# Moving the layer-norm inverse square root from the Vector engine to GpSimd, with a new placement of norm, routing, projection and maxima work in the step scripts

A Trainium2 kernel in raw Bass, reviewed for correctness before it was run.

## The reference

~~~python
import numpy as np
import jax
import jax.numpy as jnp
def _softmax(x, axis=-1):
    return jax.nn.softmax(x, axis=axis)
def _gelu(x):
    return jax.nn.gelu(x, approximate=True)
def _silu(x):
    return jax.nn.silu(x)
def _sigmoid(x):
    return jax.nn.sigmoid(x)
def _layernorm(x, axis=-1, eps=1e-05):
    m = jnp.mean(x, axis=axis, keepdims=True)
    v = jnp.var(x, axis=axis, keepdims=True)
    return (x - m) / jnp.sqrt(v + eps)
def _scatter_add(tgt, idx, src, axis=0):
    return tgt.at[idx].add(src)
def _segment_sum(src, seg, n):
    return jax.ops.segment_sum(src, seg, n)
kernel_name = 'mk_prb_d2_jaxref_r8_cee307'
def setup_inputs(seed: int=0):
    np.random.seed(seed)
    _w = jnp.asarray
    def _L0_attn_setup():
        import jax, jax.numpy as jnp
        import numpy as np
        DIM = 128
        N_HEADS = 16
        HEAD_DIM = DIM // N_HEADS
        D_LATENT = 32
        B, T = (1, 512)
        key = jax.random.key(seed)
        ks = jax.random.split(key, 6)
        s = 0.02
        return {'x': jax.random.normal(ks[0], (B, T, DIM), dtype=jnp.float32), 'W_DKV': jax.random.normal(ks[1], (DIM, D_LATENT), dtype=jnp.float32) * s, 'W_UK': jax.random.normal(ks[2], (D_LATENT, DIM), dtype=jnp.float32) * s, 'W_UV': jax.random.normal(ks[3], (D_LATENT, DIM), dtype=jnp.float32) * s, 'W_UQ': jax.random.normal(ks[4], (DIM, DIM), dtype=jnp.float32) * s, 'W_O': jax.random.normal(ks[5], (DIM, DIM), dtype=jnp.float32) * s}
    _L0_attn_in = _L0_attn_setup()
    def _L0_ffn_setup():
        import jax, jax.numpy as jnp
        import numpy as np
        BLOCK = 16
        _GRID = jnp.array([0.0, 0.5, 1.0, 1.5, 2.0, 3.0, 4.0, 6.0], dtype=jnp.float32)
        _MID = jnp.array([0.25, 0.75, 1.25, 1.75, 2.5, 3.5, 5.0], dtype=jnp.float32)
        def fp4_quant_dequant(x):
            shape = x.shape
            xb = x.reshape(shape[:-1] + (shape[-1] // BLOCK, BLOCK))
            scale = jnp.max(jnp.abs(xb), axis=-1, keepdims=True) / 6.0
            scale = jnp.maximum(scale, jnp.float32(1e-12))
            xn = xb / scale
            idx = jnp.searchsorted(_MID, jnp.abs(xn))
            q = _GRID[idx] * jnp.sign(xn) * scale
            return q.reshape(shape)
        def fp4_linear(x, w):
            xq = fp4_quant_dequant(x)
            wq = fp4_quant_dequant(w)
            return jnp.einsum('bsk,nk->bsn', xq, wq)
        key = jax.random.key(seed)
        k1, k2, k3, k4 = jax.random.split(key, 4)
        H, I = (128, 352)
        x = jax.random.normal(k1, (4, 512, H), dtype=jnp.float32)
        w_gate = jax.random.normal(k2, (I, H), dtype=jnp.float32) * 0.02
        w_up = jax.random.normal(k3, (I, H), dtype=jnp.float32) * 0.02
        w_down = jax.random.normal(k4, (H, I), dtype=jnp.float32) * 0.02
        return {'x': x, 'w_gate': w_gate, 'w_up': w_up, 'w_down': w_down}
    _L0_ffn_in = _L0_ffn_setup()
    def _L1_attn_setup():
        import jax, jax.numpy as jnp
        import numpy as np
        D_MODEL = 128
        NHEAD = 16
        HEAD_DIM = D_MODEL // NHEAD
        SCALE = float(np.sqrt(HEAD_DIM))
        key = jax.random.key(seed)
        ks = jax.random.split(key, 6)
        B, T = (2, 256)
        x = jax.random.normal(ks[0], (B, T, D_MODEL), dtype=jnp.float32)
        s = 1.0 / np.sqrt(D_MODEL)
        qkv_w = jax.random.uniform(ks[1], (3 * D_MODEL, D_MODEL), jnp.float32, -s, s)
        qkv_b = jax.random.uniform(ks[2], (3 * D_MODEL,), jnp.float32, -s, s)
        out_w = jax.random.uniform(ks[3], (D_MODEL, D_MODEL), jnp.float32, -s, s)
        out_b = jax.random.uniform(ks[4], (D_MODEL,), jnp.float32, -s, s)
        decay_alpha = jnp.full((NHEAD,), 0.1, dtype=jnp.float32)
        return {'x': x, 'qkv_w': qkv_w, 'qkv_b': qkv_b, 'out_w': out_w, 'out_b': out_b, 'decay_alpha': decay_alpha}
    _L1_attn_in = _L1_attn_setup()
    def _L1_ffn_setup():
        import jax, jax.numpy as jnp
        import numpy as np
        E, D, H = (32, 128, 128)
        TOP_K = 2
        key = jax.random.key(seed)
        k0, k1, k2, k3 = jax.random.split(key, 4)
        x = jax.random.normal(k0, (2, 256, D), dtype=jnp.float32)
        Wg = jax.random.normal(k1, (D, E), dtype=jnp.float32) * 0.02
        W1 = jax.random.normal(k2, (E, D, H), dtype=jnp.float32) * 0.02
        b1 = jnp.zeros((E, H), dtype=jnp.float32)
        W2 = jax.random.normal(k3, (E, H, D), dtype=jnp.float32) * 0.02
        b2 = jnp.zeros((E, D), dtype=jnp.float32)
        return {'x': x, 'Wg': Wg, 'W1': W1, 'b1': b1, 'W2': W2, 'b2': b2}
    _L1_ffn_in = _L1_ffn_setup()
    _d = {'L0_attn_x': _L0_attn_in['x'], 'L0_attn_W_DKV': _L0_attn_in['W_DKV'], 'L0_attn_W_UK': _L0_attn_in['W_UK'], 'L0_attn_W_UV': _L0_attn_in['W_UV'], 'L0_attn_W_UQ': _L0_attn_in['W_UQ'], 'L0_attn_W_O': _L0_attn_in['W_O'], 'L0_ffn_w_gate': _L0_ffn_in['w_gate'], 'L0_ffn_w_up': _L0_ffn_in['w_up'], 'L0_ffn_w_down': _L0_ffn_in['w_down'], 'L1_attn_qkv_w': _L1_attn_in['qkv_w'], 'L1_attn_qkv_b': _L1_attn_in['qkv_b'], 'L1_attn_out_w': _L1_attn_in['out_w'], 'L1_attn_out_b': _L1_attn_in['out_b'], 'L1_attn_decay_alpha': _L1_attn_in['decay_alpha'], 'L1_ffn_Wg': _L1_ffn_in['Wg'], 'L1_ffn_W1': _L1_ffn_in['W1'], 'L1_ffn_b1': _L1_ffn_in['b1'], 'L1_ffn_W2': _L1_ffn_in['W2'], 'L1_ffn_b2': _L1_ffn_in['b2']}
    _x0 = _d['L0_attn_x']
    _d['L0_attn_x'] = jax.random.normal(jax.random.fold_in(jax.random.key(seed), 1), (8, 512, 128), dtype=_x0.dtype)
    del _x0
    return _d
def reference(L0_attn_x, L0_attn_W_DKV, L0_attn_W_UK, L0_attn_W_UV, L0_attn_W_UQ, L0_attn_W_O, L0_ffn_w_gate, L0_ffn_w_up, L0_ffn_w_down, L1_attn_qkv_w, L1_attn_qkv_b, L1_attn_out_w, L1_attn_out_b, L1_attn_decay_alpha, L1_ffn_Wg, L1_ffn_W1, L1_ffn_b1, L1_ffn_W2, L1_ffn_b2):
    def _L0_attn_ref(x, W_DKV, W_UK, W_UV, W_UQ, W_O):
        import jax, jax.numpy as jnp
        import numpy as np
        DIM = 128
        N_HEADS = 16
        HEAD_DIM = DIM // N_HEADS
        D_LATENT = 32
        B, T = (1, 512)
        b, t, d = x.shape
        h, hd = (N_HEADS, HEAD_DIM)
        c_kv = x @ W_DKV
        k = (c_kv @ W_UK).reshape(b, t, h, hd)
        v = (c_kv @ W_UV).reshape(b, t, h, hd)
        q = (x @ W_UQ).reshape(b, t, h, hd)
        scale = 1.0 / jnp.sqrt(jnp.asarray(hd, x.dtype))
        scores = jnp.einsum('bqhd,bkhd->bhqk', q, k) * scale
        causal = jnp.tril(jnp.ones((t, t), dtype=bool))
        scores = jnp.where(causal, scores, jnp.asarray(-jnp.inf, scores.dtype))
        probs = jax.nn.softmax(scores, axis=-1)
        ctx = jnp.einsum('bhqk,bkhd->bqhd', probs, v).reshape(b, t, d)
        return ctx @ W_O
    def _L0_ffn_ref(x, w_gate, w_up, w_down):
        import jax, jax.numpy as jnp
        import numpy as np
        BLOCK = 16
        _GRID = jnp.array([0.0, 0.5, 1.0, 1.5, 2.0, 3.0, 4.0, 6.0], dtype=jnp.float32)
        _MID = jnp.array([0.25, 0.75, 1.25, 1.75, 2.5, 3.5, 5.0], dtype=jnp.float32)
        def fp4_quant_dequant(x):
            shape = x.shape
            xb = x.reshape(shape[:-1] + (shape[-1] // BLOCK, BLOCK))
            scale = jnp.max(jnp.abs(xb), axis=-1, keepdims=True) / 6.0
            scale = jnp.maximum(scale, jnp.float32(1e-12))
            xn = xb / scale
            idx = jnp.searchsorted(_MID, jnp.abs(xn))
            q = _GRID[idx] * jnp.sign(xn) * scale
            return q.reshape(shape)
        def fp4_linear(x, w):
            xq = fp4_quant_dequant(x)
            wq = fp4_quant_dequant(w)
            return jnp.einsum('bsk,nk->bsn', xq, wq)
        gate = fp4_linear(x, w_gate)
        y = fp4_linear(x, w_up)
        h = jax.nn.silu(gate) * y
        return fp4_linear(h, w_down)
    def _L1_attn_ref(x, qkv_w, qkv_b, out_w, out_b, decay_alpha):
        import jax, jax.numpy as jnp
        import numpy as np
        D_MODEL = 128
        NHEAD = 16
        HEAD_DIM = D_MODEL // NHEAD
        SCALE = float(np.sqrt(HEAD_DIM))
        B, T, D = x.shape
        qkv = x @ qkv_w.T + qkv_b
        qkv = qkv.reshape(B, T, 3, NHEAD, HEAD_DIM).transpose(2, 0, 3, 1, 4)
        q, k, v = (qkv[0], qkv[1], qkv[2])
        logits = jnp.einsum('bhqd,bhkd->bhqk', q, k) / SCALE
        pos = jnp.arange(T, dtype=jnp.float32)
        dist = jnp.abs(pos[None, :] - pos[:, None])
        alpha = jax.nn.softplus(decay_alpha)
        logits = logits - alpha[:, None, None] * dist[None]
        attn = jax.nn.softmax(logits, axis=-1)
        out = jnp.einsum('bhqk,bhkd->bhqd', attn, v)
        out = out.transpose(0, 2, 1, 3).reshape(B, T, D)
        out = out @ out_w.T + out_b
        return out
    def _L1_ffn_ref(x, Wg, W1, b1, W2, b2):
        import jax, jax.numpy as jnp
        import numpy as np
        E, D, H = (32, 128, 128)
        TOP_K = 2
        orig_shape = x.shape
        xf = x.reshape(-1, x.shape[-1])
        scores = jax.nn.softmax(xf @ Wg, axis=-1)
        top_w, top_idx = jax.lax.top_k(scores, TOP_K)
        top_w = jax.nn.softmax(top_w, axis=-1)
        combine = jnp.sum(jax.nn.one_hot(top_idx, E, dtype=xf.dtype) * top_w[..., None], axis=1)
        hdn = jax.nn.gelu(jnp.einsum('td,edh->eth', xf, W1) + b1[:, None, :], approximate=False)
        y_e = jnp.einsum('eth,ehd->etd', hdn, W2) + b2[:, None, :]
        y = jnp.einsum('etd,te->td', y_e, combine)
        return y.reshape(orig_shape)
    x = L0_attn_x
    xn = _layernorm(x, axis=-1)
    x = x + _L0_attn_ref(xn, L0_attn_W_DKV, L0_attn_W_UK, L0_attn_W_UV, L0_attn_W_UQ, L0_attn_W_O) + _L0_ffn_ref(xn, L0_ffn_w_gate, L0_ffn_w_up, L0_ffn_w_down)
    xn = _layernorm(x, axis=-1)
    x = x + _L1_attn_ref(xn, L1_attn_qkv_w, L1_attn_qkv_b, L1_attn_out_w, L1_attn_out_b, L1_attn_decay_alpha) + _L1_ffn_ref(xn, L1_ffn_Wg, L1_ffn_W1, L1_ffn_b1, L1_ffn_W2, L1_ffn_b2)
    return x
_drawn_inputs = setup_inputs
def setup_inputs(seed=0):
    import zlib
    import numpy as np
    out = dict(_drawn_inputs(seed))
    spreads = {'L1_attn_decay_alpha': (0.10000000149011612, 0.6),
     'L1_ffn_b1': (0.0, 0.8),
     'L1_ffn_b2': (0.0, 0.1)}
    factors = {'L0_attn_W_DKV': 8.0,
     'L0_attn_W_UK': 8.0,
     'L0_attn_W_UV': 8.0,
     'L0_attn_W_UQ': 8.0,
     'L0_attn_W_O': 8.0,
     'L0_ffn_w_gate': 4.307,
     'L0_ffn_w_up': 4.183,
     'L0_ffn_w_down': 4.118,
     'L1_ffn_W1': 3.053,
     'L1_ffn_W2': 2.758,
     'L1_attn_qkv_b': 3.832}
    for name, (base, spread) in spreads.items():
        noise = np.random.default_rng([zlib.crc32(name.encode()), seed]).standard_normal(out[name].shape)
        drawn = base * np.exp(spread * noise) if base else spread * noise
        out[name] = jnp.asarray(drawn.astype(out[name].dtype))
    for name, factor in factors.items():
        out[name] = (out[name] * factor).astype(out[name].dtype)
    return out
~~~

## The kernel before

This version passed the check below.

Parts that the change does not touch are left out, as marked.

~~~python
from contextlib import ExitStack
import numpy as np
import concourse.bass as bass
from concourse import mybir
F32 = mybir.dt.float32
BF16 = mybir.dt.bfloat16
I32 = mybir.dt.int32
ALU = mybir.AluOpType
ACT = mybir.ActivationFunctionType
AX = mybir.AxisListType.X
P = 128
D = 128
SEQS = 8
T = 512
NT = T // P
TILES = SEQS * NT
HEADS = 16
HD = D // HEADS
LATENT = 32
FF = 352
FFC = 3
BLK = 16
EXPERTS = 32
SLOT_TILES = 96
HALF = HEADS // 2
PAIRS = HALF // 2
GROUP = 4
STEP_GROUPS = 3
LAYER_HALVES = 2 * SEQS
HALVES = 2 * LAYER_HALVES
STEPS = HALVES + 2
SCATTER_STEPS = range(LAYER_HALVES + 4, LAYER_HALVES + 8)
EXPERT_STEPS = range(LAYER_HALVES + 8, LAYER_HALVES + 16)
assert SLOT_TILES == STEP_GROUPS * GROUP * len(EXPERT_STEPS)
ROW = D + 1
NO_TOKEN = 2 * TILES * P
EPS = 1e-5
SCALE = float(1.0 / np.sqrt(np.float32(HD)))
Q_PARTS = (0, 0, 0, 1, 1, 2)
K_PARTS = (0, 1, 2, 0, 1, 0)
PRODUCT_ROWS = len(Q_PARTS) * HD
BIAS_ROWS = 2 * 2 * 3
MAX_ROW = PRODUCT_ROWS + BIAS_ROWS
ROWS = MAX_ROW + 3
A_ROWS = MAX_ROW
HEAD_ROWS = 64
assert ROWS <= HEAD_ROWS
NEG = -1e30
ROUND = 1.5 * 2.0 ** 23
def score_units(layer):
    a, b = [], []
    if layer == 1:
        a = [(i, [2 * p, 2 * p + 1]) for p in range(PAIRS) for i in range(NT)]
        b = [(kt, [2 * p, 2 * p + 1]) for kt in range(NT) for p in range(PAIRS)]
    else:
        heads_at_once = {1: 8, 2: 4, 3: 2, 4: 2}
        for i in reversed(range(NT)):
            n = heads_at_once[i + 1]
            a += [(i, list(range(h, h + n))) for h in range(0, HALF, n)]
        for kt in range(NT):
            n = heads_at_once[NT - kt]
            b += [(kt, list(range(h, h + n))) for h in range(0, HALF, n)]
    return a, b
PV_LAG = 1
RING = 4
BANK_PAIRS = 3
def value_groups(layer):
    units = score_units(layer)[1]
    groups, heads = [], 4
    for m, (kt, hs) in enumerate(units):
        if heads >= 4:
            groups.append([])
            heads = 0
        groups[-1].append(m)
        heads += len(hs)
    assert heads >= 4
    return groups
def projections(layer):
    return ["C", "Q", "K"] if layer == 0 else ["Q", "K"]
def layer_of(half):
    return half // LAYER_HALVES
def finished(k):
    return (k - 4) // 2 if k % 2 == 0 else 2 * SEQS - 1
def routing_steps():
    at = {k: [] for k in range(STEPS)}
    for b in range(SEQS):
        k = 2 * b + 4
        if k < LAYER_HALVES:
            at[k] += [(9, ("LS", b))]
            at[k + 1] += [(3, ("RS", b)), (4, ("LN", b)), (6, ("XT", b)), (8, ("LG", b)), (9, ("R0", b))]
            at[k + 2] += [(2, ("R1", b)), (3, ("R2", b)), (4, ("R3", b)), (6, ("R4", b)), (8, ("R5", b)), (10, ("RN", b))]
            at[k + 3] += [(1, ("R6", b)), (2, ("R7", b))]
        else:
            at[k] += [(6, ("LS", b)), (7, ("RS", b)), (9, ("LN", b)), (11, ("XT", b)), (13, ("LG", b))]
            at[k + 1] += [(s, ("R%d" % j, b)) for j, s in enumerate((3, 4, 5, 6, 7, 8, 11, 12))] + [(10, ("RN", b))]
    return at
def script(k):
    units_a = list(range(len(score_units(layer_of(k))[0]))) if k < HALVES else []
    units_b = list(range(len(score_units(layer_of(k - 2))[1]))) if k >= 2 else []
    out = []
    if k == 0:
        out += [("PJ", p) for p in projections(0)]
    n_slots = len(units_a) or 16
    wide = n_slots == 16
    side = list(routing_steps()[k])
    if 1 <= k <= HALVES:
        side += [(0, ("MS", 0)), (2, ("MT", 0))]
    if k % 2 == 0:
        if k >= 4:
            side += [(1, ("OT", 1)), (3, ("ONT", 0)), (5, ("WO", 0))]
        if k < HALVES:
            side.append((12 if k in EXPERT_STEPS else 8 if wide else 7, ("V", 0)))
        if k // 2 + 1 < 2 * SEQS:
            layer = (k // 2 + 1) // SEQS
            at = {"C": 4, "Q": 6, "K": 8} if layer == 0 else {"Q": 7, "K": 9 if wide else 8}
            side += [(at[p], ("PN", p)) for p in projections(layer)]
    elif k >= 3:
        side.append((1, ("OT", 0)))
    if k == LAYER_HALVES + 3:
        side += [(12, ("F", 0)), (13, ("TE", 0)), (14, ("F", 1)), (15, ("F", 2))]
    if k in SCATTER_STEPS[1:3]:
        first = 4 * (k - SCATTER_STEPS[1])
        at = range(4, 12) if k % 2 else (4, 6, 10, 11, 12, 13, 14, 15)
        side += list(zip(at, [(what, b) for b in range(first, first + 4) for what in ("CT", "CB")]))
    if k in EXPERT_STEPS:
        at = (4, 6, 8, 10, 11, 11, 13, 14, 15) if k % 2 == 0 else (3, 4, 5, 8, 9, 9, 12, 13, 14)
        side += list(zip(at, [(what, e) for what in ("EX", "EH", "EY") for e in range(STEP_GROUPS)]))
    done_b = 0
    groups = value_groups(layer_of(k - 2)) if units_b else []
    due = 0
    for s in range(n_slots):
        here = [what for at, what in side if at == s]
        upto = len(units_b) * (s + 1) // n_slots
        while done_b < upto:
            out.append(("B", done_b))
            done_b += 1
        if s in units_a and ("A", s) not in out:
            out.append(("A", s))
        while due < len(groups) and done_b > groups[due][-1] + PV_LAG:
            out.append(("PV", due))
            due += 1
        if ("EH", 1) in here:
# ... lines 143 to 145 left out
    if units_b:
        out += [("PV", m) for m in range(due, len(groups))]
        out.append(("OC", 0))
    if k == STEPS - 1:
        out += [("OT", 1), ("ONT", 0), ("WO", 0)]
    return out
class Counts:
    def __init__(self, per_step):
        self.c = [0]
        for n in per_step:
            self.c.append(self.c[-1] + n)
    def at(self, k):
        return self.c[k]
ROUTE = tuple("R%d" % j for j in range(8))
MISC = ("PJ", "PN", "V", "MT", "OT", "ONT", "WO", "EX", "EH", "EY", "XT", "LG", "RN", "TE", "CT", "CB")
class Net:
# ... lines 162 to 164 left out
    def sb(self, name, shape, dt=F32, ctx=None):
        return (ctx or self.ctx).enter_context(self.nc.sbuf_tensor(name, shape, dt))
    def pb(self, name, shape, dt=F32, ctx=None):
        return (ctx or self.ctx).enter_context(self.nc.psum_tensor(name, shape, dt))
    def sem(self, name, ctx=None):
        return (ctx or self.ctx).enter_context(self.nc.semaphore(name))
    def dram(self, name, shape, dt=F32):
        return self.nc.dram_tensor(name, shape, dt, kind="Internal").ap()
def allocate_constants(n):
# ... lines 174 to 187 left out
    n.slot_tile = n.sb("slot_tile", [SLOT_TILES, 1])
    n.row_id = n.sb("row_id", [P, 2, TILES], I32)
    n.mean = n.sb("mean", [P, TILES])
    n.rstd = n.sb("rstd", [P, TILES])
    n.alpha_parts = n.sb("alpha_parts", [P, 3, HEADS // 2 + 1])
    n.Q = n.sb("Q", [P, 4, PAIRS, T], BF16)
# ... lines 194 to 220 left out
def load_stack(n, sp, half):
    t = half % 2
    for s, dst in enumerate((n.Q, n.K)):
        src = n.scr[half // 2 % 2, s, HALF * t:HALF * (t + 1)].rearrange("(q two) r t -> two r q t", two=2)
        for b in range(2):
            sp.dma_start(dst[HEAD_ROWS * b:HEAD_ROWS * b + PRODUCT_ROWS, half % 4], src[b]).then_inc(n.stack_loaded[half % 4], 16)
def split_in_three(n, pool, f, parts3, base, done):
    pool.tensor_tensor(f, f, parts3[0], ALU.subtract).then_inc(n.split_step, 1)
    pool.wait_ge(n.split_step, base + 1)
    pool.tensor_tensor(parts3[1], f, n.zeros[0:f.shape[0], :], ALU.add).then_inc(n.split_step, 1)
    pool.wait_ge(n.split_step, base + 2)
    pool.tensor_tensor(parts3[2], f, parts3[1], ALU.subtract).then_inc(done, 1)
QUANT_STEPS = 7
UP = 2.0 ** 64
OVER_TWO = 0x20800000
HALVES_AT_TWO = 0x0B400000
HALVES_UP = 1.5 * 2.0 ** -42
def quant_scales(dve, v, am, sc, rs, sem, base):
    dve.tensor_reduce(am, v, AX, ALU.max, apply_absolute_value=True).then_inc(sem, 1)
    dve.wait_ge(sem, base + 1)
    dve.tensor_scalar(sc, am, float(np.float32(1.0 / 6.0)) * UP, float(np.float32(1e-12)) * UP, ALU.mult, ALU.max).then_inc(sem, 1)
    dve.wait_ge(sem, base + 2)
    dve.reciprocal(rs, sc).then_inc(sem, 1)
def quant_grid(dve, v, rs, x, unit, sem, base):
    dve.wait_ge(sem, base + 3)
    dve.tensor_tensor(blocks(x), blocks(v), bc(rs, BLK), ALU.mult).then_inc(sem, 1)
    dve.wait_ge(sem, base + 4)
    dve.tensor_scalar(unit.bitcast(I32), x.bitcast(I32), OVER_TWO, HALVES_AT_TWO, ALU.bitwise_and, ALU.bitwise_or
                      ).then_inc(sem, 1)
    dve.wait_ge(sem, base + 5)
# ... lines 251 to 264 left out
def first_layer_ffn(n):
    nc, I = n.nc, n.ins
    HW = NT * FF
    A = HEADS // 2 + 1
    W = 2 * FFC * D + FF
    rem = FF - 2 * P
    x_v = I["L0_attn_x"].rearrange("b (i p) d -> p (b i) d", p=P)
    with ExitStack() as c:
# ... lines 273 to 276 left out
        st = n.sb("bn", [P, TILES, 6], ctx=c)
        dm, m2, sd = (n.sb("bn_" + x, [P, TILES], ctx=c) for x in ("dm", "m2", "sd"))
        wguT = n.sb("wguT", [P, 2 * FF], ctx=c)
        wdT = n.sb("wdT", [P, FFC, D], ctx=c)
# ... lines 281 to 300 left out
        S = {x: n.sem("ffn_" + x, c) for x in (
# ... lines 302 to 311 left out
        STATS = TILES + 8
        with nc.Block() as block:
# ... lines 314 to 356 left out
            def _(dve):
# ... lines 358 to 376 left out
                def statistics():
# ... lines 378 to 383 left out
                    dve.tensor_tensor(n.mean[:], st[:, :, 1], st[:, :, 4], ALU.add).then_inc(bn_step, 1)
                    dve.tensor_tensor(dm[:], st[:, :, 1], st[:, :, 4], ALU.subtract).then_inc(bn_step, 1)
                    dve.tensor_tensor(m2[:], st[:, :, 2], st[:, :, 5], ALU.add).then_inc(bn_step, 1)
                    dve.wait_ge(bn_step, v + 3)
                    dve.tensor_scalar(n.mean[:], n.mean[:], 0.5, None, ALU.mult).then_inc(bn_step, 1)
                    dve.tensor_tensor(dm[:], dm[:], dm[:], ALU.mult).then_inc(bn_step, 1)
                    dve.wait_ge(bn_step, v + 5)
                    dve.scalar_tensor_tensor(m2[:], dm[:], float(P // 4), m2[:], ALU.mult, ALU.add).then_inc(bn_step, 1)
                    dve.wait_ge(bn_step, v + 6)
                    dve.tensor_scalar(m2[:], m2[:], 1.0 / D, EPS, ALU.mult, ALU.add).then_inc(bn_step, 1)
                    dve.wait_ge(sd_ready, 1)
                    dve.reciprocal(n.rstd[:], sd[:]).then_inc(bn_step, 1)
                def scales(w, b, p):
                    dve.wait_ge(*((S["normed"], 2 * b + 2) if w == "x" else (S["h_ready"], NT * b + NT)))
# ... lines 398 to 445 left out
            def _(act):
# ... lines 447 to 500 left out
                act.wait_ge(bn_step, TILES + 7)
                act.activation(sd[:], m2[:], ACT.Sqrt).then_inc(sd_ready, 1)
                run_ffn_steps([(1, a5), (1, a5_rest), (0, a10), (2, a1_rest)], project)
            @block.gpsimd
            def _(pool):
                def nx(b, p):
# ... lines 507 to 514 left out
                    pool.wait_ge(S["normed"], 2 * b + 1)
                    pool.tensor_tensor(xv, xv, bc(n.rstd[:, tiles], D), ALU.mult).then_inc(S["normed"], 1)
                def scale(w, b, p, turned):
                    pool.wait_ge(S[w + "_grid"], QUANT_STEPS * (b + 1))
# ... lines 519 to 640 left out
def load_attention_weights(n, sp, layer):
# ... lines 642 to 653 left out
    for j in range(4):
        for r in range(4):
            loads.append((a["o"][32 * j + HD * r:32 * j + HD * (r + 1), :], wo_v[j, r]))
    for dst, src in loads:
        sp.dma_start(dst, src).then_inc(n.aw_loaded[layer], 16)
    return 16 * len(loads)
def attention(n):
    nc, I = n.nc, n.ins
    with ExitStack() as c:
        L = "a_"
        W = n.aw
        Q, K, V = n.Q, n.K, n.V
# ... lines 666 to 673 left out
        ON = n.sb(L + "ON", [P, NT, D], ctx=c)
        ONT = n.sb(L + "ONT", [P, T], ctx=c)
# ... lines 676 to 678 left out
        a_ready = n.sem(L + "scores_for_max_ready", c)
        a_free = n.sem(L + "maxima_taken", c)
        b_ready = n.sem(L + "scores_for_exp_ready", c)
        p_ready = n.sem(L + "exp_ready", c)
        pv_done = n.sem(L + "pv_done", c)
        o_copied = n.sem(L + "outputs_copied", c)
        den_ready = n.sem(L + "den_ready", c)
        misc_ready, misc_free, parts_ready, parts_written = n.misc_ready, n.misc_free, n.parts_ready, n.parts_written
        xnT_loaded, stack_loaded = n.xnT_loaded, n.stack_loaded
        max_split = n.sem(L + "max_split", c)
        max_loaded = [n.sem(L + f"max_loaded{s}", c) for s in range(4)]
        xn1 = n.sb("xn1", [P, NT, D], ctx=c)
        xnT1 = n.sb("xnT1", [P, T], ctx=c)
        stats = n.sb("ln_stats", [P, NT, 6], ctx=c)
        mean, dm, m2, rstd = (n.sb("ln_" + x, [P, NT], ctx=c) for x in ("mean", "dm", "m2", "rstd"))
        ln_step, xn_ready, xnT1_stored, eyes, bias_scaled, xn_copied = (
            n.sem(x, c) for x in ("ln_step", "xn_ready", "xnT1_stored", "alpha_eyes", "bias_scaled", "xn_copied"))
        xn_all = n.slots_flat[:, 0:TILES * ROW].rearrange("p (t d) -> p t d", d=ROW)
        ids = n.slots_flat[:, 0:TILES * ROW].bitcast(I32).rearrange("p (t d) -> p t d", d=ROW)[:, :, D]
        units = [score_units(x) for x in range(2)]
        scripts = [script(k) for k in range(STEPS)]
        def counts(*kinds):
            return Counts([sum(x[0] in kinds for x in scripts[k]) for k in range(STEPS)])
        nA, nB, nM, nO = counts("A"), counts("B"), counts(*MISC), counts("OC")
        nPV, nMT, nOT = counts("PV"), counts("MT"), counts("OT")
        nQK = Counts([sum(x[0] in ("PJ", "PN") and x[1] != "C" for x in scripts[k]) for k in range(STEPS)])
        group_of_unit = [nPV.at(k) + j for k in range(2, STEPS)
                         for j, members in enumerate(value_groups(layer_of(k - 2))) for _ in members]
        in_order = [(what, (nA if what == "A" else nB).at(k) + arg) for k in range(STEPS)
                    for what, arg in scripts[k] if what in ("A", "B")]
        place_of = {x: r for r, x in enumerate(in_order)}
        def wait_for_banks(pe, what, u):
# ... lines 711 to 715 left out
        def ot_index(k, pos):
            return nOT.at(k) + sum(x[0] == "OT" for x in scripts[k][:pos])
        def misc_index(k, pos):
            return nM.at(k) + sum(x[0] in MISC for x in scripts[k][:pos])
        def find_misc(k, what):
            return misc_index(k, scripts[k].index(what))
        logits_taken = {arg: misc_index(k, pos) + 1 for k in range(STEPS)
                        for pos, (what, arg) in enumerate(scripts[k]) if what == "LG"}
        xn_turned = {arg: misc_index(k, pos) + 1 for k in range(STEPS)
                     for pos, (what, arg) in enumerate(scripts[k]) if what == "XT"}
        def loads(half):
            return half // 4 + 1
# ... lines 728 to 730 left out
        xs = n.slots_flat[:, 0:G3 * GROUP * ROW].rearrange("p (e t d) -> p e t d", e=G3, t=GROUP)
        xs_id = n.slots_flat[:, 0:G3 * GROUP * ROW].bitcast(I32).rearrange("p (e t d) -> p e t d", e=G3, t=GROUP)
        wsz = 2 * D + 1
        w0 = G3 * GROUP * ROW
# ... lines 735 to 740 left out
        E = EXPERTS
# ... lines 742 to 745 left out
        ys = [spare[:, 0, :], spare[:, 1, :], before[:, 0:NT * D // E, :].rearrange("p t e -> p (t e)")]
        sent_id = n.sb("r_sent_id", [P, 2, G3, GROUP], I32, ctx=c)
        slot_sum = n.sb("r_slot_sum", [P, 2, TILES], ctx=c)
        tail = TILES * ROW
# ... lines 750 to 769 left out
        def expert_round(k):
            return k - EXPERT_STEPS[0] + 1
        with nc.Block() as block:
            @block.sync
            def _(sp):
# ... lines 775 to 803 left out
                def step(k):
                    for pos, (what, arg) in enumerate(scripts[k]):
                        if what == "PN" and arg == "K":
                            write_parts(k, (k // 2 + 1) % 2, False)
                        elif what == "MT":
                            sp.wait_ge(misc_free, misc_index(k, pos) + 1)
                            for b in range(2):
# ... lines 811 to 814 left out
                            if k % 2 == 1 and (k + 1) // 2 + 1 < 2 * SEQS:
                                b = (k + 1) // 2 + 1
                                if b >= SEQS:
                                    sp.wait_ge(xnT1_stored, 16 * (b + 1 - SEQS))
                                load_xnT(n, sp, b)
                        elif what in ("EX", "EY") and k != EXPERT_STEPS[-1]:
                            group = STEP_GROUPS * (k - EXPERT_STEPS[0] + 1) + arg
                            sp.wait_ge(misc_free, misc_index(k, pos) + 1)
                            if what == "EX":
                                sp.dma_start(xs[:, arg], slot_rows(n.xs_dram, group)).then_inc(xs_loaded[arg], 16)
                            else:
                                load_weights(arg, group * GROUP)
                        elif what == "XT":
                            sp.wait_ge(misc_free, misc_index(k, pos) + 1)
                            b = arg
                            sp.dma_start(n.xnT1_dram[b:b + 1].rearrange("o d t -> d (o t)"), xnT1[:]).then_inc(xnT1_stored, 16)
                    if k + 2 < HALVES:
                        if k >= 2:
# ... lines 833 to 838 left out
                    if k == 3:
                        load_attention_weights(n, sp, 1)
                    if k == EXPERT_STEPS[0] - 1:
                        sp.wait_ge(misc_free, find_misc(SCATTER_STEPS[2], ("CB", SEQS - 1)) + 1)
                        sp.wait_ge(placed, 16 * 2 * TILES)
# ... lines 844 to 846 left out
                    if k == HALVES:
                        for e in range(STEP_GROUPS):
                            sp.wait_ge(results_sent[e], 16 * GROUP * len(EXPERT_STEPS))
                        for b in range(4):
                            load_results(b)
# ... lines 852 to 862 left out
            def _(pe):
# ... lines 864 to 877 left out
                def step(k):
                    t = k % 2
                    for pos, (what, arg) in enumerate(scripts[k]):
# ... lines 881 to 903 left out
                        elif what == "V":
# ... lines 905 to 912 left out
                            m.then_inc(misc_ready, 1)
                        elif what == "MT":
                            pe.wait_ge(max_split, 4 * nMT.at(k) + 4)
                            for i in range(NT):
# ... lines 917 to 919 left out
                        elif what == "XT":
                            pe.wait_ge(xn_ready, arg + 1)
                            for i in range(NT):
                                m = pe.transpose(psM[:, i * P:(i + 1) * P], xn1[:, i, :], n.ident[:])
# ... lines 924 to 970 left out
                        elif what == "A":
# ... lines 972 to 974 left out
                            if arg == 0:
                                pe.wait_ge(stack_loaded[k % 4], stacks(k))
                                if k == LAYER_HALVES:
                                    pe.wait_ge(eyes, 3)
                            banks = psS[:, wait_for_banks(pe, "A", u)]
                            w = T if layer == 1 else (i + 1) * P
# ... lines 981 to 1016 left out
                        elif what == "PV":
# ... lines 1018 to 1032 left out
                            m.then_inc(pv_done, 1)
                        elif what == "OT":
                            pe.wait_ge(o_copied, nO.at(k) + (1 if k == STEPS - 1 and arg == 1 else 0))
                            for i in range(NT):
# ... lines 1037 to 1053 left out
            def _(act):
                def project(k, pos, b, arg):
# ... lines 1056 to 1060 left out
                    s = "QK".index(arg)
                    done = nQK.at(k) + (2 if scripts[k][pos][0] == "PN" and k == 0 else 0)
                    if done:
                        act.wait_ge(parts_ready, done)
                        act.wait_ge(parts_written, 96 * done)
                    bias, scale = (0.0, 1.0) if layer == 0 else (W[1]["bk"][:], 1.0)
                    if arg == "Q":
# ... lines 1068 to 1071 left out
                def step(k):
                    if k == LAYER_HALVES - 3:
                        act.wait_ge(n.aw_loaded[1], 16 * 23)
                        act.activation(W[1]["bqs"][:], W[1]["bq"][:], ACT.Copy, scale=SCALE).then_inc(bias_scaled, 1)
                        act.wait_ge(bias_scaled, 1)
                    for pos, (what, arg) in enumerate(scripts[k]):
                        if what == "PN":
                            project(k, pos, k // 2 + 1, arg)
                        elif what == "MT":
                            act.wait_ge(misc_ready, misc_index(k, pos) + 1)
                            if k > 2:
# ... lines 1083 to 1094 left out
                        elif what == "OC":
                            act.wait_ge(pv_done, nPV.at(k + 1))
                            act.activation(Ob[:, k % 2, :], psO[:], ACT.Copy).then_inc(o_copied, 1)
                        elif what == "XT":
                            act.wait_ge(misc_ready, misc_index(k, pos) + 1)
                            if arg:
                                act.wait_ge(xnT1_stored, 16 * arg)
                            act.activation(xnT1[:], psM[:], ACT.Copy).then_inc(misc_free, 1)
                        elif what == "R0":
                            act.wait_ge(shifted, arg + 1)
                            act.activation(pr[:], pr[:], ACT.Exp).then_inc(acted, 1)
# ... lines 1106 to 1125 left out
            def _(dve):
# ... lines 1127 to 1139 left out
                def route(b, stage):
# ... lines 1141 to 1143 left out
                    mx, sm, rs, top1, top2, id1, dif, id2, w_0 = (small[:, j, :] for j in range(9))
                    if stage == "R0":
                        dve.wait_ge(misc_free, logits_taken[b])
                        then(dve.tensor_reduce(mx, logits[:], AX, ALU.max))
# ... lines 1148 to 1158 left out
                    elif stage == "R4":
                        find_top(top2)
                    elif stage == "R5":
                        mark_top(id2, hot_b[1])
                        dve.tensor_tensor(count[:], hot_b[0], hot_b[1], ALU.add).then_inc(count_ready, 1)
                        dve.tensor_tensor(dif, top2, top1, ALU.subtract).then_inc(gap_ready, 1)
                    elif stage == "R6":
                        dve.wait_ge(acted, 2 * b + 2)
                        then(dve.tensor_scalar(w_0, dif, 1.0, None, ALU.add))
                        then(dve.reciprocal(weight[0], w_0))
                        then(dve.tensor_tensor(weight[1], dif, weight[0], ALU.mult))
                    elif stage == "R7":
                        then(dve.tensor_tensor(pr[:], hot_b[0], bc(weight[0], E), ALU.mult))
                        then(dve.tensor_tensor(eq[:], hot_b[1], bc(weight[1], E), ALU.mult))
                        dve.tensor_tensor(combine[:, tiles, :], eq[:], pr[:], ALU.add).then_inc(combined, 1)
                def inverse_root(y, v, t):
                    then(dve.tensor_scalar(y.bitcast(I32), v.bitcast(I32), -0.5, float(0x5F3759DF), ALU.mult, ALU.add))
                    for _ in range(3):
                        then(dve.scalar_tensor_tensor(t, y, -0.5, y, ALU.mult, ALU.mult))
                        then(dve.tensor_tensor(t, t, v, ALU.mult))
                        then(dve.scalar_tensor_tensor(y, t, 1.5, y, ALU.add, ALU.mult))
                def place(stage):
                    if stage == 0:
                        then(dve.tensor_scalar(nt[:], run[:], 1.0 / P, (P - 1) / P - 0.498, ALU.mult, ALU.add))
                        then(dve.tensor_scalar(nt[:], nt[:], ROUND, None, ALU.add))
                        then(dve.tensor_scalar(nt[:], nt[:], -ROUND, None, ALU.add))
                        then(dve.tensor_copy(ends[0][:], nt[:]))
                        for at, d in enumerate((1, 2, 4, 8, 16)):
                            src, dst = ends[at % 2], ends[1 - at % 2]
                            dve.tensor_copy(dst[:, 0:d], src[:, 0:d])
                            then(dve.tensor_tensor(dst[:, d:], src[:, d:], src[:, :E - d], ALU.add))
                        then(dve.tensor_scalar(cmp[:], ends[1][0:SLOT_TILES, :], n.slot_tile[:], None, ALU.is_le))
                        then(dve.tensor_reduce(te[:], cmp[:], AX, ALU.add))
                        dve.tensor_scalar(te[:], te[:], float(E - 1), None, ALU.min).then_inc(te_ready, 1)
                        then(dve.tensor_tensor(first[:], ends[1][:], nt[:], ALU.subtract))
                        then(dve.tensor_scalar(first[:], first[:], float(P), None, ALU.mult))
                        then(dve.tensor_tensor(before[:], before[:], first[:].unsqueeze(1).broadcast_to([P, TILES, E]), ALU.add))
                    else:
# ... lines 1197 to 1217 left out
                def step(k):
                    for pos, (what, arg) in enumerate(scripts[k]):
                        if what == "A":
# ... lines 1221 to 1224 left out
                            dve.wait_ge(a_ready, u + 1)
                            pairs = len(heads) // 2
                            src = psS[:, place_of["A", u] % BANK_PAIRS, :, 0:pairs * w].rearrange("p b (x w) -> p b x w", w=w)
                            dve.tensor_reduce(maxes[:, k % 2, i, :, heads[0] // 2:heads[0] // 2 + pairs], src, AX,
                                              ALU.max, negate=True).then_inc(a_free, 1)
                        elif what == "MS":
                            dve.wait_ge(a_free, nA.at(k))
                            if k > 1:
                                dve.wait_ge(misc_ready, find_misc(k - 1, ("MT", 0)) + 1)
                            split_max(maxes[:, (k - 1) % 2], 4 * nMT.at(k))
                        elif what == "LS":
                            b = arg
                            dve.wait_ge(misc_free, find_misc(k, ("WO", 0)) + 1)
                            for i in range(NT):
                                dve.bn_stats(stats[:, i, :], n.x[:, b * NT + i, :]).then_inc(ln_step, 1)
                            dve.wait_ge(ln_step, 9 * b + 4)
                            dve.tensor_tensor(mean[:], stats[:, :, 1], stats[:, :, 4], ALU.add).then_inc(ln_step, 1)
                            dve.tensor_tensor(dm[:], stats[:, :, 1], stats[:, :, 4], ALU.subtract).then_inc(ln_step, 1)
                            dve.tensor_tensor(m2[:], stats[:, :, 2], stats[:, :, 5], ALU.add).then_inc(ln_step, 1)
                            dve.wait_ge(ln_step, 9 * b + 7)
                            dve.tensor_scalar(mean[:], mean[:], 0.5, None, ALU.mult).then_inc(ln_step, 1)
                            dve.tensor_tensor(dm[:], dm[:], dm[:], ALU.mult).then_inc(ln_step, 1)
                            dve.wait_ge(ln_step, 9 * b + 9)
                        elif what == "RS":
                            then(dve.scalar_tensor_tensor(m2[:], dm[:], float(P // 4), m2[:], ALU.mult, ALU.add))
                            then(dve.tensor_scalar(m2[:], m2[:], 1.0 / D, EPS, ALU.mult, ALU.add))
                            inverse_root(rstd[:], m2[:], dm[:])
                        elif what == "LN":
                            b = arg
                            if b:
                                dve.wait_ge(xn_copied, b)
                                dve.wait_ge(misc_ready, xn_turned[b - 1])
                            for i in range(NT):
                                m = dve.tensor_scalar(xn1[:, i, :], n.x[:, b * NT + i, :],
                                                      mean[:, i:i + 1], rstd[:, i:i + 1], ALU.subtract, ALU.mult)
                            m.then_inc(xn_ready, 1)
                        elif what == "LG":
                            dve.wait_ge(misc_ready, misc_index(k, pos) + 1)
                            dve.tensor_copy(logits[:], psM[:, 0:NT * E].rearrange("p (i e) -> p i e", e=E)).then_inc(misc_free, 1)
                        elif what in ROUTE:
                            route(arg, what)
                        elif what == "RN":
                            b = arg
                            dve.wait_ge(misc_ready, misc_index(k, pos) + 1)
                            then(dve.tensor_tensor(before[:, b * NT:(b + 1) * NT, :],
# ... lines 1270 to 1291 left out
                        elif what == "V":
# ... lines 1293 to 1298 left out
                            m.then_inc(misc_free, 1)
                        elif what == "OT":
                            if k == STEPS - 1 and arg == 1:
                                for b in range(4, SEQS):
# ... lines 1303 to 1332 left out
            def _(pool):
                def scatter(index):
                    j, t = index // TILES, index % TILES
                    pool.indirect_dma_start(
                        out=n.xs_dram, out_offset=bass.IndirectOffsetOnAxis(ap=n.slots[:, j, t:t + 1], axis=0),
                        in_=n.slots_flat[:, t * ROW:(t + 1) * ROW], in_offset=None).then_inc(placed, 16)
                def set_ids(j):
                    pool.tensor_copy(ids, n.row_id[:, j, :]).then_inc(ids_set, 1)
                    pool.wait_ge(ids_set, j + 1)
                def send_result(k, e, i):
                    if i == 0:
                        pool.wait_ge(misc_free, find_misc(k, ("EY", e)) + 1)
                    pool.indirect_dma_start(
                        out=n.y_dram, out_offset=bass.IndirectOffsetOnAxis(ap=sent_id[:, k % 2, e, i:i + 1], axis=0),
                        in_=ys[e][:, i * D:(i + 1) * D], in_offset=None).then_inc(results_sent[e], 16)
                to_send = []
                def step(k):
                    splits = nQK.at(k) + (2 if k == 0 else 0)
                    for pos, (what, arg) in enumerate(scripts[k]):
                        if what == "PN" and arg != "C":
                            pool.wait_ge(misc_free, misc_index(k, pos) + 1)
                            s = "QK".index(arg)
                            split_in_three(n, pool, qkf[:, s, :], [parts[:, s, x, :] for x in range(3)], 2 * splits, parts_ready)
                            splits += 1
                        elif what == "LN":
                            b = arg
                            pool.wait_ge(xn_ready, b + 1)
                            pool.tensor_tensor(xn_all[:, b * NT:(b + 1) * NT, 0:D], xn1[:],
                                               n.zeros[:].rearrange("p (i d) -> p i d", d=D), ALU.add).then_inc(xn_copied, 1)
                        elif what == "A" and k in SCATTER_STEPS:
                            index = len(units[1][0]) * (k - SCATTER_STEPS[0]) + arg
                            if index % TILES == 0:
                                pool.wait_ge(xn_copied, SEQS)
                                if index:
                                    pool.wait_ge(placed, 16 * TILES)
                                set_ids(index // TILES)
                                pool.wait_ge(slots_ready, index // TILES + 1)
                            pool.wait_ge(a_free, nA.at(k) + arg)
                            scatter(index)
                        elif what == "EY":
# ... lines 1373 to 1379 left out
                    if 1 <= k <= 3:
                        pool.tensor_tensor(
                            n.alpha_eye[:, :, k - 1], n.eye[:].unsqueeze(1).broadcast_to([P, HEADS // 2, HEAD_ROWS]),
                            n.alpha_parts[:, k - 1, 1:].unsqueeze(2).broadcast_to([P, HEADS // 2, HEAD_ROWS]), ALU.mult
                        ).then_inc(eyes, 1)
                for k in range(STEPS):
                    step(k)
def program(nc, ins, out):
    n = Net(nc, ins, out)
    with n.ctx:
# ... lines 1390 to 1394 left out
        n.alpha_eye = n.sb("alpha_eye", [P, HEADS // 2, 3, HEAD_ROWS], BF16)
        n.slots = n.sb("slots", [P, 2, TILES], I32)
        n.weights = n.sb("weights", [P, 2, TILES])
        n.tile_expert = n.sb("tile_expert", [1, SLOT_TILES], I32)
        attention(n)
INPUTS = ['L0_attn_x', 'L0_attn_W_DKV', 'L0_attn_W_UK', 'L0_attn_W_UV', 'L0_attn_W_UQ', 'L0_attn_W_O',
# ... lines 1401 to 1403 left out
def const_arrays():
# ... lines 1405 to 1424 left out
    return {
        "c_ident": np.eye(P, dtype=np.float32),
        "c_eye": np.tile(np.eye(HEAD_ROWS, dtype=np.float32), (2, 1)),
# ... lines 1428 to 1433 left out
        "c_qpat": np.tile(pat.reshape(-1, T), (2, 1)),
# ... lines 1435 to 1439 left out
def kernel(**inputs):
# ... lines 1441 to 1445 left out
    a["alpha_rows"] = np.tile(np.repeat(a["L1_attn_decay_alpha"], 4), 2).reshape(P, 1)
# ... lines 1447 to 1452 left out
    ins = {k: nc.dram_tensor("in_" + k, v.shape, mybir.dt.from_np(v.dtype), kind="ExternalInput").ap()
           for k, v in a.items()}
    out = nc.dram_tensor("out", (SEQS, T, D), F32, kind="ExternalOutput").ap()
# ... lines 1456 to 1459 left out
~~~

## The change

The second layer norm needs 1/sqrt(var+eps) for each token, and its three Newton rounds of small dependent instructions were occupying the busy Vector engine. The Vector engine now computes the moments and the bit-trick first guess (`LT`), GpSimd runs the Newton rounds (`RS`), and the Vector engine applies the result (`LN`). The semaphores `root_guessed` and `rooted` hand the work over and back. Slots of `MT`, `OT`, `C`, `XT`, `LG`, `R0` and `R7` are shifted so that each engine finds its inputs ready when it reaches an item.

~~~diff
--- before.py
+++ after.py
@@ -60,8 +60,9 @@
         for kt in range(NT):
             n = heads_at_once[NT - kt]
             b += [(kt, list(range(h, h + n))) for h in range(0, HALF, n)]
     return a, b
+RS_STEPS = 12
 PV_LAG = 1
 RING = 4
 BANK_PAIRS = 3
 def value_groups(layer):
@@ -86,13 +87,13 @@
     for b in range(SEQS):
         k = 2 * b + 4
         if k < LAYER_HALVES:
             at[k] += [(9, ("LS", b))]
-            at[k + 1] += [(3, ("RS", b)), (4, ("LN", b)), (6, ("XT", b)), (8, ("LG", b)), (9, ("R0", b))]
+            at[k + 1] += [(3, ("LT", b)), (4, ("RS", b)), (6, ("LN", b)), (7, ("XT", b)), (9, ("LG", b)), (10, ("R0", b))]
             at[k + 2] += [(2, ("R1", b)), (3, ("R2", b)), (4, ("R3", b)), (6, ("R4", b)), (8, ("R5", b)), (10, ("RN", b))]
-            at[k + 3] += [(1, ("R6", b)), (2, ("R7", b))]
+            at[k + 3] += [(1, ("R6", b)), (4, ("R7", b))]
         else:
-            at[k] += [(6, ("LS", b)), (7, ("RS", b)), (9, ("LN", b)), (11, ("XT", b)), (13, ("LG", b))]
+            at[k] += [(6, ("LS", b)), (7, ("LT", b)), (8, ("RS", b)), (10, ("LN", b)), (11, ("XT", b)), (13, ("LG", b))]
             at[k + 1] += [(s, ("R%d" % j, b)) for j, s in enumerate((3, 4, 5, 6, 7, 8, 11, 12))] + [(10, ("RN", b))]
     return at
 def script(k):
     units_a = list(range(len(score_units(layer_of(k))[0]))) if k < HALVES else []
@@ -103,20 +104,20 @@
     n_slots = len(units_a) or 16
     wide = n_slots == 16
     side = list(routing_steps()[k])
     if 1 <= k <= HALVES:
-        side += [(0, ("MS", 0)), (2, ("MT", 0))]
+        side += [(0, ("MS", 0)), (2 if k in EXPERT_STEPS else 4 if k % 2 == 0 else 5, ("MT", 0))]
     if k % 2 == 0:
         if k >= 4:
             side += [(1, ("OT", 1)), (3, ("ONT", 0)), (5, ("WO", 0))]
         if k < HALVES:
             side.append((12 if k in EXPERT_STEPS else 8 if wide else 7, ("V", 0)))
         if k // 2 + 1 < 2 * SEQS:
             layer = (k // 2 + 1) // SEQS
-            at = {"C": 4, "Q": 6, "K": 8} if layer == 0 else {"Q": 7, "K": 9 if wide else 8}
+            at = {"C": 2, "Q": 6, "K": 8} if layer == 0 else {"Q": 7, "K": 9 if wide else 8}
             side += [(at[p], ("PN", p)) for p in projections(layer)]
     elif k >= 3:
-        side.append((1, ("OT", 0)))
+        side.append((1 if k in EXPERT_STEPS else 2, ("OT", 0)))
     if k == LAYER_HALVES + 3:
         side += [(12, ("F", 0)), (13, ("TE", 0)), (14, ("F", 1)), (15, ("F", 2))]
     if k in SCATTER_STEPS[1:3]:
         first = 4 * (k - SCATTER_STEPS[1])
@@ -690,10 +691,11 @@
         xn1 = n.sb("xn1", [P, NT, D], ctx=c)
         xnT1 = n.sb("xnT1", [P, T], ctx=c)
         stats = n.sb("ln_stats", [P, NT, 6], ctx=c)
         mean, dm, m2, rstd = (n.sb("ln_" + x, [P, NT], ctx=c) for x in ("mean", "dm", "m2", "rstd"))
-        ln_step, xn_ready, xnT1_stored, eyes, bias_scaled, xn_copied = (
-            n.sem(x, c) for x in ("ln_step", "xn_ready", "xnT1_stored", "alpha_eyes", "bias_scaled", "xn_copied"))
+        ln_step, xn_ready, xnT1_stored, eyes, bias_scaled, xn_copied, root_guessed, rooted = (
+            n.sem(x, c) for x in ("ln_step", "xn_ready", "xnT1_stored", "alpha_eyes", "bias_scaled", "xn_copied",
+                                  "root_guessed", "rooted"))
         xn_all = n.slots_flat[:, 0:TILES * ROW].rearrange("p (t d) -> p t d", d=ROW)
         ids = n.slots_flat[:, 0:TILES * ROW].bitcast(I32).rearrange("p (t d) -> p t d", d=ROW)[:, :, D]
         units = [score_units(x) for x in range(2)]
         scripts = [script(k) for k in range(STEPS)]
@@ -1170,14 +1172,8 @@
                     elif stage == "R7":
                         then(dve.tensor_tensor(pr[:], hot_b[0], bc(weight[0], E), ALU.mult))
                         then(dve.tensor_tensor(eq[:], hot_b[1], bc(weight[1], E), ALU.mult))
                         dve.tensor_tensor(combine[:, tiles, :], eq[:], pr[:], ALU.add).then_inc(combined, 1)
-                def inverse_root(y, v, t):
-                    then(dve.tensor_scalar(y.bitcast(I32), v.bitcast(I32), -0.5, float(0x5F3759DF), ALU.mult, ALU.add))
-                    for _ in range(3):
-                        then(dve.scalar_tensor_tensor(t, y, -0.5, y, ALU.mult, ALU.mult))
-                        then(dve.tensor_tensor(t, t, v, ALU.mult))
-                        then(dve.scalar_tensor_tensor(y, t, 1.5, y, ALU.add, ALU.mult))
                 def place(stage):
                     if stage == 0:
                         then(dve.tensor_scalar(nt[:], run[:], 1.0 / P, (P - 1) / P - 0.498, ALU.mult, ALU.add))
                         then(dve.tensor_scalar(nt[:], nt[:], ROUND, None, ALU.add))
@@ -1236,22 +1232,27 @@
                             b = arg
                             dve.wait_ge(misc_free, find_misc(k, ("WO", 0)) + 1)
                             for i in range(NT):
                                 dve.bn_stats(stats[:, i, :], n.x[:, b * NT + i, :]).then_inc(ln_step, 1)
+                        elif what == "LT":
+                            b = arg
                             dve.wait_ge(ln_step, 9 * b + 4)
+                            if b:
+                                dve.wait_ge(rooted, RS_STEPS * b)
                             dve.tensor_tensor(mean[:], stats[:, :, 1], stats[:, :, 4], ALU.add).then_inc(ln_step, 1)
                             dve.tensor_tensor(dm[:], stats[:, :, 1], stats[:, :, 4], ALU.subtract).then_inc(ln_step, 1)
                             dve.tensor_tensor(m2[:], stats[:, :, 2], stats[:, :, 5], ALU.add).then_inc(ln_step, 1)
                             dve.wait_ge(ln_step, 9 * b + 7)
                             dve.tensor_scalar(mean[:], mean[:], 0.5, None, ALU.mult).then_inc(ln_step, 1)
                             dve.tensor_tensor(dm[:], dm[:], dm[:], ALU.mult).then_inc(ln_step, 1)
                             dve.wait_ge(ln_step, 9 * b + 9)
-                        elif what == "RS":
                             then(dve.scalar_tensor_tensor(m2[:], dm[:], float(P // 4), m2[:], ALU.mult, ALU.add))
                             then(dve.tensor_scalar(m2[:], m2[:], 1.0 / D, EPS, ALU.mult, ALU.add))
-                            inverse_root(rstd[:], m2[:], dm[:])
+                            dve.tensor_scalar(rstd[:].bitcast(I32), m2[:].bitcast(I32), -0.5, float(0x5F3759DF), ALU.mult, ALU.add
+                                              ).then_inc(root_guessed, 1)
                         elif what == "LN":
                             b = arg
+                            dve.wait_ge(rooted, RS_STEPS * (b + 1))
                             if b:
                                 dve.wait_ge(xn_copied, b)
                                 dve.wait_ge(misc_ready, xn_turned[b - 1])
                             for i in range(NT):
@@ -1344,8 +1345,21 @@
                         pool.wait_ge(misc_free, find_misc(k, ("EY", e)) + 1)
                     pool.indirect_dma_start(
                         out=n.y_dram, out_offset=bass.IndirectOffsetOnAxis(ap=sent_id[:, k % 2, e, i:i + 1], axis=0),
                         in_=ys[e][:, i * D:(i + 1) * D], in_offset=None).then_inc(results_sent[e], 16)
+                def inverse_root(b):
+                    pool.wait_ge(root_guessed, b + 1)
+                    done = RS_STEPS * b
+                    for _ in range(3):
+                        pool.tensor_tensor(dm[:], rstd[:], rstd[:], ALU.mult).then_inc(rooted, 1)
+                        pool.wait_ge(rooted, done + 1)
+                        pool.tensor_tensor(dm[:], dm[:], m2[:], ALU.mult).then_inc(rooted, 1)
+                        pool.wait_ge(rooted, done + 2)
+                        pool.tensor_scalar(dm[:], dm[:], -0.5, 1.5, ALU.mult, ALU.add).then_inc(rooted, 1)
+                        pool.wait_ge(rooted, done + 3)
+                        pool.tensor_tensor(rstd[:], rstd[:], dm[:], ALU.mult).then_inc(rooted, 1)
+                        done += 4
+                        pool.wait_ge(rooted, done)
                 to_send = []
                 def step(k):
                     splits = nQK.at(k) + (2 if k == 0 else 0)
                     for pos, (what, arg) in enumerate(scripts[k]):
@@ -1353,8 +1367,10 @@
                             pool.wait_ge(misc_free, misc_index(k, pos) + 1)
                             s = "QK".index(arg)
                             split_in_three(n, pool, qkf[:, s, :], [parts[:, s, x, :] for x in range(3)], 2 * splits, parts_ready)
                             splits += 1
+                        elif what == "RS":
+                            inverse_root(arg)
                         elif what == "LN":
                             b = arg
                             pool.wait_ge(xn_ready, b + 1)
                             pool.tensor_tensor(xn_all[:, b * NT:(b + 1) * NT, 0:D], xn1[:],
~~~

## The check

The check is the build for the chip, then a run in the instruction-level simulator with its race detector on. The run must end, and the outputs must be finite and agree with the reference within bounds. The ways it can end:

A. it passes
B. a data race: two accesses to the same memory (SBUF, PSUM or DRAM) that nothing orders, a PSUM bank conflict among them
C. a semaphore race: a wait that different increments can meet, or an increment or clear that is not ordered with a wait and can change what the wait sees
D. deadlock or hang: instructions wait on each other for ever, whether the build finds the cycle, the simulator stops, or the run times out
E. NaN or inf turns up in an output or on the way
F. wrong values: finite, but they differ from the reference by more than the check allows
G. a read of memory that was never written or still holds another tile's data, or an access out of bounds
H. the build refuses the kernel: no space, an operand or instruction that the hardware rules do not allow, or a check of the builder such as low-precision accumulation
I. the chip stops the program with an error

## The review, before the run

**The handover itself.** GpSimd waits `pool.wait_ge(root_guessed, b + 1)` before it touches `dm`, `m2` or `rstd`. The Vector engine wrote `m2` and last read `dm` under `then(...)` before issuing the guess, so those accesses are ordered.

Each round raises `rooted` four times and there are three rounds, so 12 = `RS_STEPS`. The waits `done + 1`, `done + 2`, `done + 3` and `done` all match that count. Every dependent GpSimd pair has a wait between its members.

`LN` waits for 12(b+1). The next `LT` waits for 12b before it rewrites `mean`, `dm` and `m2`. `LN(b-1)`'s reads of `rstd` are complete before the guess: PE waits for `xn_ready` in `XT(b-1)`, and the Vector engine waits for `misc_ready` behind it in `LG(b-1)`; GpSimd has also passed `xn_ready` for that sequence. `ln_step` still rises by 9 per sequence: 4 in `LS`, 5 in `LT`.

**Numerics.** y·(1.5 − 0.5·y²·v) is the same Newton step as before. The first guess is unchanged.

**Deadlock.** `LT`, `RS`, `LN`, `XT`, `LG` and `R0` stand in causal order in the script that every engine walks. Layer-0 steps have 4+4+2+1 = 11 slots, so slot 10 for `R0` is still emitted.

**Moved PSUM work.** `misc_index` is computed from the script, so the counts follow the moves of `MT`, `OT` and `C`. `C` already preceded `V` within a step, so moving it to slot 2 does not change which latent is live. Loads of `xnT` still follow the `MT` wait.

**Routing scratch.** `pr` is one buffer, used without a sequence index. `R0(b)` fills it and ACT exponentiates it in place: `act.wait_ge(shifted, arg + 1)`, then `act.activation(pr[:], pr[:], ACT.Exp)`. `R7(b)` uses it again as scratch: `then(dve.tensor_tensor(pr[:], hot_b[0], bc(weight[0], E), ALU.mult))`. So `R7(b)` must come before `R0(b+1)`.

- For b = 0 to 4, `R7(b)` is in step 2b+7 at slot 4. `R0(b+1)` is in the same step at slot 10. This is safe.
- For b = 5, k = 14, so `R6(5)` and `R7(5)` fall in step 17 at slots 1 and 4.
- For b = 6, k = 16, which takes the `else` branch. Step 17 gets `R0(6)` at slot 3 and `R1(6)` at slot 4, from `enumerate((3, 4, 5, 6, 7, 8, 11, 12))`.
- The Vector engine therefore runs `R6(5)`, `R0(6)`, `R7(5)`, `R1(6)`. With `R7` at slot 2, as before, the order was right.

After `R0(6)` raises `shifted`, ACT may start its in-place Exp on `pr`. The Vector engine's `R7(5)` writes `pr` without waiting for `acted`; its first instruction has no wait in front of it.

Could something else order the two? Between them the Vector engine does only `A4`, which waits for `a_ready`. Step 17 has 11 B units over 16 slots, giving the order A0, B0, A1, B1, A2, A3, B2, A4.

With three bank pairs, PE's A4 needs A2 drained by the Vector engine. PE's B2 needs B1 drained by ACT in slot 2, before ACT reaches `R0(6)`. Neither wait reaches ACT's Exp. `PV0` comes after A4 and the Vector engine does not wait for it.

So the Vector engine's write and ACT's read and write of `pr` are unordered. Whichever lands first, `R1(6)` would also find sequence 5's products where the exponentials of sequence 6 belong. Its routing would then be wrong, but the detector should speak before any output is compared.

**Other steps.** Step 19 holds `R0(7)` to `R7(7)`, and `R7(6)` is done in step 17, so no other pair is inverted. `LG(6)` stays at slot 13 of step 16, after `R5(5)`.

**Build.** The only new kind of instruction is GpSimd's `tensor_scalar` with two immediates on fp32 SBUF. It touches no PSUM, and two more semaphores are a small addition.

Least trusted: `(4, ("R7", b))` against `R0` of the first sequence on the `else` schedule, in step 17.

A 6%, B 82%, C 1%, D 2%, E 1%, F 6%, G 1%, H 1%, I 0%.

Forecast: B.

## The result

The version failed with a data race.

~~~text
RaceCondition: Single-core race (core 0)
WRITE(r_pr) without proper synchronization with prior op WRITE(r_pr) which is DVE instruction #826, but this WRITE is only synchronized with DVE instructions through #825.
Prior Instruction I-21332 : DVE TensorTensor wait:S[r_chain]>=140 out=[dt.float32@r_pr_set:[[128, 128], [1, 128]]] in=[dt.float32@r_logits_set:[[128, 128], [1, 128]], dt.float32@r_small_set:[[36, 128], [1, 4], [0, 32]]] op=AluOpType.subtract  update:S[r_shifted]++1
Current Instruction I-21335 : DVE TensorTensor out=[dt.float32@r_pr_set:[[128, 128], [1, 128]]] in=[dt.bfloat16@slots_flat_set+8896:[[12352, 128], [1, 128]], dt.float32@weights_set+20:[[64, 128], [1, 4], [0, 32]]] op=AluOpType.mult  update:S[r_chain]++1
~~~

## The repair

A later version passed the same check. Against the failing version:

~~~diff
--- before.py
+++ after.py
@@ -84,19 +84,19 @@
     return (k - 4) // 2 if k % 2 == 0 else 2 * SEQS - 1
 def routing_steps():
     at = {k: [] for k in range(STEPS)}
     for b in range(SEQS):
         k = 2 * b + 4
         if k < LAYER_HALVES:
             at[k] += [(9, ("LS", b))]
             at[k + 1] += [(3, ("LT", b)), (4, ("RS", b)), (6, ("LN", b)), (7, ("XT", b)), (9, ("LG", b)), (10, ("R0", b))]
             at[k + 2] += [(2, ("R1", b)), (3, ("R2", b)), (4, ("R3", b)), (6, ("R4", b)), (8, ("R5", b)), (10, ("RN", b))]
-            at[k + 3] += [(1, ("R6", b)), (4, ("R7", b))]
+            at[k + 3] += [(1, ("R6", b)), (4 if k + 3 < LAYER_HALVES else 2, ("R7", b))]
         else:
             at[k] += [(6, ("LS", b)), (7, ("LT", b)), (8, ("RS", b)), (10, ("LN", b)), (11, ("XT", b)), (13, ("LG", b))]
             at[k + 1] += [(s, ("R%d" % j, b)) for j, s in enumerate((3, 4, 5, 6, 7, 8, 11, 12))] + [(10, ("RN", b))]
     return at
 def script(k):
     units_a = list(range(len(score_units(layer_of(k))[0]))) if k < HALVES else []
     units_b = list(range(len(score_units(layer_of(k - 2))[1]))) if k >= 2 else []
     out = []
     if k == 0:
~~~

## Why

**The fault.** `pr` is one buffer shared by all sequences, and at least two stages write it. `R0(b)` fills it with logits minus maximum and ACT exponentiates it in place: `act.wait_ge(shifted, arg + 1)`, then `act.activation(pr[:], pr[:], ACT.Exp)`. `R7(b)` later uses it as scratch: `then(dve.tensor_tensor(pr[:], hot_b[0], bc(weight[0], E), ALU.mult))`. In the printed lines nothing but script order keeps `R7(b)` ahead of `R0(b+1)`.

The change moved `R7` from slot 2 to slot 4: `at[k + 3] += [(1, ("R6", b)), (4, ("R7", b))]`. For b = 0 to 4 the next `R0` comes from the same branch, in the same step at slot 10, so the order holds.

For b = 5, k is 14, so `R7(5)` lands in step 17 at slot 4. For b = 6, k is 16, which is not below `LAYER_HALVES` = 16, so the other branch applies. It puts `R0(6)` in step 17 at slot 3. The Vector engine's program is then `R6(5)`, `R0(6)`, `R7(5)`, `R1(6)`.

**The message.** The prior instruction subtracts a `r_small` column from `r_logits` into `r_pr` and raises `r_shifted`. That is `R0`. The current one multiplies a bf16 tensor by `weights_set+20` into `r_pr`, which is `R7`. Read in elements, as the step 64 = 2 × 32 suggests, offset 20 is tile 20 = 5 × 4, the first tile of sequence 5. So the pair is `R0(6)` and `R7(5)`.

The subtract raises only `r_shifted`, whose printed waiter is ACT. It does not raise `r_chain`, the semaphore the Vector engine's `then(...)` instructions raise. The multiply carries no wait, so the detector finds it ordered only through #825, one short of the subtract at #826. By the review's trace of step 17 the same multiply is also unordered against ACT's Exp of `pr`. The detector did not print that pair.

**The repair.** Its only line is `(4 if k + 3 < LAYER_HALVES else 2, ("R7", b))`. Here k + 3 = 2b + 7, so b = 0 to 4 keep slot 4, and b = 5, with 17 not below 16, returns to slot 2. Step 17 then runs `R6(5)`, `R7(5)`, `R0(6)`, as the earlier passing version did.

This is a cure, because it restores the lifetimes: sequence 5 finishes with `pr` before sequence 6 fills it. A wait in front of `R7(5)` would probably have satisfied the detector while leaving sequence 5's products in `pr` before `R1(6)` (not run).

The GpSimd Newton rounds, `root_guessed`, `rooted`, `LT`, and the moves of `MT`, `OT`, `C`, `XT`, `LG` and the layer-0 `R0` all stand unchanged in the version that passed. They have nothing to do with the fault.

**Not settled.** The lines of `R1` to `R3` are left out, so how sequence 6 consumes `pr` is read from the stage order alone. `R7(5)` also writes `eq`, and the evidence does not show whether that clashed with another stage. The size of any error in the output is not shown.

## On a chip

Harm is likely, though no chip run is shown. The skill's TensorE page says the Vector engine's queue is strictly in order, so by code order `R7(5)` overwrites `pr` between `R0(6)` and `R1(6)` while ACT may be exponentiating it. Depending on timing, sequence 6's routing or sequence 5's combine weights, or both, would be wrong, and nothing in the printed code would report it; this rests on the code and that page.

## The review in hindsight

The review named the letter and the cause. The deciding step was to evaluate both branches of `routing_steps` at their seam: "b = 5, k = 14" gives step 17 slot 4, while b = 6 takes the `else` branch and gives step 17 slot 3. Before that it had named `R0` and `R7` as stages that use `pr`.

Two points were loose. It expected the clash between `R7(5)` and ACT's Exp, while the tool reported `R0(6)`'s own subtract on the Vector engine against `R7(5)`. The review's observation that the multiply "has no wait in front of it" covers that pair as well, but it did not list two writes of one engine as a race.

"Whichever lands first, `R1(6)` would also find sequence 5's products" claims too much. If ACT's Exp read `pr` before the multiply wrote it and wrote after it, `pr` would hold sequence 6's exponentials, and sequence 5's combine, which reads `pr` two instructions after the multiply, could be the one at risk.

## What to carry to other kernels

When items in a hand-written schedule move, list every scratch buffer without a trip index and check that the last use for trip b precedes the first use for trip b+1. Do this at the seam where one placement rule gives way to another; here the trips under one rule were safe and only the crossing pair was inverted. Two compute instructions on the Vector engine are not ordered for the detector by program order alone: a producer that signals only a semaphore for another engine leaves its own engine's next writer unsynchronised, unless some wait or explicit drain in front of that writer covers the producer.
